# A change to a kernel

A Trainium2 kernel in raw Bass. Each change is traced through the code before it is run; then its result is given, and at the end why.

## The inputs

From the reference program:

~~~python
kernel_name = 'mk_adaln_ffn_d1_seqx_r2_ff45a4'
~~~

The reference program's inputs, by name, type and shape:

~~~text
x: float32 [32, 128, 2048]
cond_128: float32 [32, 128]
fside_S_0: float32 [128]
L0_cond_weight: float32 [128, 32, 9]
L0_cond_c_weight: float32 [128, 128]
L0_ffn_gate: float32 [8, 16]
L0_ffn_kernel: float32 [2048, 2048]
L0_ffn_bias: float32 [2048]
L0_ffn_lora_A: float32 [16, 32, 2048]
L0_ffn_lora_B: float32 [16, 2048, 32]
L0_ffn_lora_A_shared: float32 [32, 2048]
L0_ffn_lora_B_shared: float32 [2048, 32]
~~~

## The kernel

This version passes the check below. Parts that the changes do not touch are left out, as marked.

~~~python
from contextlib import ExitStack
import concourse.bass as bass
from concourse import mybir
F32 = mybir.dt.float32
F32R = mybir.dt.float32r
ALU = mybir.AluOpType
AX_X = mybir.AxisListType.X
P = 128
NS, CH, L = 32, 128, 2048
GR, TAPS = 4, 9
GC = CH // GR
S4 = 4
WIN = 16
HALF = L // 2
NCH = WIN // 2
XW = P + 2
NB, RANK, NL = 8, 32, 16
R2 = 2 * RANK
R8 = P // NL
RK = RANK // R8
# ... lines 21 to 30 stand in the diff
TAPS_OF = [(2, 1, 1, 0, 12, 0), (5, 0, 2, 0, 4, 12), (3, 2, 1, 0, 12, 4), (1, 0, 1, 4, 12, 0), (4, 3, 1, 0, 8, 8),
           (0, 3, 0, 8, 12, 0)]
GROUPS = (2, 0, 3, 1)
OUTER = (5, 0)
def build(nc, x, cond, conv_bias, conv_w, c_weight, gate, W, ffn_bias, lora_A, lora_B, lora_As, lora_Bs, out):
    def dram(name, shape, dt=F32):
        return nc.dram_tensor(name, shape, dt, kind="Internal").ap()
    ctx_d = dram("ctx_d", (NS, CH))
    mixed_A = dram("mixed_A", (2, P, NB, RK, NCH * R8))
    mixed_B = dram("mixed_B", (NB * R8, RK, L))
    shared_B = dram("shared_B", (RANK, L))
    part_1 = dram("part_1", (NP, P, P))
    part_2 = dram("part_2", (NP, P, P))
    ax_first = dram("ax_first", (NP, P, P))
# ... lines 45 to 50 stand in the diff
    with ExitStack() as ctx:
        def sb(name, shape, dt=F32):
            return ctx.enter_context(nc.sbuf_tensor(name, shape, dt))
        def sem(name):
            return ctx.enter_context(nc.semaphore(name))
        w_hi = sb("w_hi", [P, SLOTS, HALF], F32R)
        w_lo = sb("w_lo", [P, SLOTS, HALF], F32R)
        y_t = sb("y_t", [P, 2, NCH, 2, P], F32R)
        st = sb("st", [P, 4, HALF])
        g = sb("g", [P, 8, HALF])
        x_raw = sb("x_raw", [P, L])
        x_q = sb("x_q", [P, GR, S4, XW])
        x_hi = sb("x_hi", [P, GR, S4, XW], F32R)
        x_lo = sb("x_lo", [P, GR, S4, XW], F32R)
        cw = sb("cw", [P, 2, GR, 3, P], F32R)
        b_raw = sb("b_raw", [P, HALF])
        b_hi = sb("b_hi", [P, HALF], F32R)
        b_two = sb("b_two", [P, HALF], F32R)
        a_raw = sb("a_raw", [P, NCH * RANK])
        as_sb = sb("as_sb", [P, 2, NCH, RANK])
# ... lines 71 to 77 left out
        ax_hl = sb("ax_hl", [P, 2, 2, P], F32R)
# ... lines 79 to 82 left out
        acc = ctx.enter_context(nc.psum_tensor("acc", [P, 2, 2, 512], F32))
        cps = ctx.enter_context(nc.psum_tensor("cps", [P, 4, 512], F32))
        W_v = W.rearrange("(w t) (c m) -> c t w m", t=WIN, m=HALF)
        B11, B12 = W_v[0, 0:NCH], W_v[1, 0:NCH]
        B21, B22 = W_v[0, NCH:WIN], W_v[1, NCH:WIN]
# ... lines 88 to 90 left out
        acc_flat = [acc[:, b].rearrange("p a n -> p (a n)") for b in range(2)]
        y_conv = g[:, 0:2, :].rearrange("p a (k o) -> p (a k) o", o=P)
        y_in_buf = [g[:, 2 + b] for b in range(2)]
        xres = [g[:, 4 + b] for b in range(2)]
        stage = [g[:, 6 + b] for b in range(2)]
        u2_buf = [g[:, b] for b in range(2)]
        other = [x_raw[:, b * HALF:(b + 1) * HALF] for b in range(2)]
# ... lines 98 to 100 left out
        ax_ps = cps[:, 2, 0:2 * P]
        ax_words = ax_hl[:].bitcast(F32)
        axd_words = axd_hl[:].bitcast(F32)
# ... lines 104 to 109 stand in the diff
        bias_bc = b_raw[0:NS, 544:672]
        ctx_sum = b_raw[0:NS, 672:800]
# ... lines 112 to 173 left out
        bias_ready = sem("bias_ready")
# ... lines 175 to 184 left out
        form_in = sem("form_in")
        form_done = sem("form_done")
        form_out = sem("form_out")
        t_in = [sem(f"t_in{k}") for k in range(4)]
        w_hi_ready = sem("w_hi_ready")
        w_lo_ready = sem("w_lo_ready")
        w_used = sem("w_used")
# ... lines 192 to 199 left out
        x_lo_ready = sem("x_lo_ready")
        cb_in = [sem("cb_in0"), sem("cb_in1")]
        conv_done = sem("conv_done")
# ... lines 203 to 208 left out
        other_in = [sem("other_in0"), sem("other_in1")]
        diff_ready = sem("diff_ready")
        s_out = [sem("s_out0"), sem("s_out1")]
        y_in = [sem("y_in0"), sem("y_in1")]
        y_hi_ready = sem("y_hi_ready")
        y_lo_ready = sem("y_lo_ready")
# ... lines 215 to 233 left out
        axd_out = sem("axd_out")
        axs_in = [sem("axs_in0"), sem("axs_in1")]
        b_in = sem("b_in")
# ... lines 237 to 242 stand in the diff
        evac_dve = sem("evac_dve")
        evac_u = sem("evac_u")
        stage_in = [sem("stage_in0"), sem("stage_in1")]
        stage_out = [sem("stage_out0"), sem("stage_out1")]
        xres_in = [sem("xres_in0"), sem("xres_in1")]
        pre_added = sem("pre_added")
        u2_in = [sem("u2_in0"), sem("u2_in1")]
        u4_out = [sem("u4_out0"), sem("u4_out1")]
# ... lines 251 to 255 left out
        def has_conv(u):
            return u < NU and u // NP in (0, 2)
# ... lines 258 to 267 left out
        def diff_index(u):
            return (NP if u // NP == 6 else 0) + u % NP
# ... lines 270 to 273 left out
        def lora_index(u):
            return LORA_PHASES.index(u // NP) * NP + u % NP
# ... lines 276 to 281 left out
        def b_index(u):
            return lora_index(u) // 2
# ... lines 284 to 291 left out
        def _(sp):
# ... lines 293 to 316 left out
            def load_t(f, c):
                k = NCH * f + c
                if k >= 4:
                    sp.wait_ge(w_lo_ready, k - 3)
# ... lines 321 to 326 stand in the diff
                    sp.wait_ge(a_lo_ready, ax_index(u) // 2)
# ... lines 328 to 380 left out
            def load_b(u):
                f, b = u // NP, u % NP // 2
                n = b_index(u)
                cols = slice(0, HALF) if f in (1, 4) else slice(HALF, L)
                if n >= 1:
                    sp.wait_ge(b_lo_ready, n)
                if f == 1 and b == 0:
                    sp.wait_ge(bmix_out, 16 * NP)
                    sp.wait_ge(bs_out, 64)
                if f == 4 and b == 0:
                    sp.wait_ge(y_lo_ready, 3 * NP)
                    sp.wait_ge(s_out[1], 16 * NP)
                for rows in (0, R2):
                    sp.dma_start(b_raw[rows:rows + RANK, :], mixed_B.rearrange("(b r) k m -> b k r m", b=NB)[b][:, :, cols]
                                 ).then_inc(b_in, 16)
                if b == 0 and f != 6:
                    for rows in (RANK, R2 + RANK):
                        sp.dma_start(b_raw[rows:rows + RANK, :], shared_B[:, cols]).then_inc(bsh_in, 16)
# ... lines 399 to 415 left out
            def store_stage(u):
                f, p, b = u // NP, u % NP, u % 2
                if f == 0:
                    sp.wait_ge(evac_act, u + 1)
                else:
                    sp.wait_ge(evac_dve, u - NP + 1)
                dst = {0: E1_d[p], 1: out[2 * p][:, 0:HALF], 2: U2_d[p], 3: U3_d[p], 4: out[2 * p + 1][:, 0:HALF],
                       5: out[2 * p + 1][:, HALF:L], 6: out[2 * p][:, HALF:L]}[f]
                sp.dma_start(dst, stage[b]).then_inc(stage_out[b], 16)
# ... lines 425 to 461 left out
            store_y(1)
# ... lines 463 to 469 stand in the diff
                    store_part(pu)
                if pf == 1:
                    sp.wait_ge(ax_ready, ax_index(pu) + 1)
                    sp.dma_start(ax_first[pu % NP], ax[:]).then_inc(ax1_out, 16)
                if f == 2:
                    for i, (ready, buf, dst) in enumerate(((s1_ready, s1_buf, S1_d), (s2_ready, s2_buf, S2_d))):
                        sp.wait_ge(ready, p + 1)
                        sp.dma_start(dst[p], buf).then_inc(s_out[i], 16)
# ... lines 478 to 515 left out
                if u == NP - 1:
                    sp.wait_ge(y_lo_ready, NP)
                    sp.wait_ge(yc_out[0], 16 * NP)
                    sp.dma_start(Bs_raw.rearrange("p (k r) -> p k r", r=RANK),
                                 lora_Bs.rearrange("(k p) r -> p k r", p=P)).then_inc(bs_raw_in, 16)
                if u == NP:
# ... lines 522 to 530 stand in the diff
                    store_stage(pu)
                if pf == 4:
                    sp.wait_ge(ax_lo_ready, final_index(pu) + 1)
                    sp.dma_start(axs_2[pu % NP], ax_words[:, pu % 2]).then_inc(axs_out[pu % 2], 16)
                    sp.wait_ge(axd_lo_ready, pu % NP + 1)
                    sp.dma_start(axs_d[pu % NP], axd_words).then_inc(axd_out, 16)
# ... lines 537 to 559 left out
                if pf == 5:
                    sp.wait_ge(evac_u, pu - 5 * NP + 1)
# ... lines 562 to 572 stand in the diff
            V = nc.gpsimd
            V.memset(ident[:], 0.0).then_inc(id_ready, 1)
# ... lines 575 to 577 left out
            for j in range(NCH):
# ... lines 579 to 581 left out
                else:
                    pool.wait_ge(form_out, 64 * j)
                for i, quarter in enumerate((B11, B12, B21, B22)):
                    V.dma_start(g[:, 2 + i], quarter[j]).then_inc(form_in, 16)
# ... lines 586 to 591 stand in the diff
            def split_t(f, c):
                k = NCH * f + c
                act.wait_ge(t_in[k % 4], 16 * (k // 4 + 1))
                if f >= 2 and c < 3:
                    act.wait_ge(main_done, NP * (f - 1))
# ... lines 597 to 602 stand in the diff
            def x_rearrange(v):
                act.wait_ge(x_in, 16 * (v + 1))
                x_split_wait(act, v - 1)
                for gr in range(2):
                    for r in range(S4):
                        ins = x_rearrange_one(gr, r)
                ins.then_inc(xq_act, 1)
# ... lines 610 to 617 left out
            def y_hi(u):
# ... lines 619 to 632 left out
                else:
                    act.wait_ge(y_in[b], 16 * (y_index(u) // 2 + 1))
                    src = y_in_buf[b]
                A.copy(y_buf[b][:, :, 0, :], src.rearrange("p (k o) -> p k o", o=P)).then_inc(y_hi_ready, 1)
            def a_split(u):
# ... lines 638 to 641 left out
                if p == 0:
                    if f == 0:
                        act.wait_ge(as_copied, 1)
                    A.copy(a_parts[:, :, RANK:R2], as_sb[:, 1 if f in (1, 4) else 0]).then_inc(as_hi_ready, 1)
                act.wait_ge(a_in, 16 * (a // 2 + 1))
                A.copy(a_parts[:, :, 0:RANK].rearrange("p c (k r) -> p c k r", k=RK), a_in_order).then_inc(a_hi_ready, 1)
            def b_split(u):
# ... lines 649 to 655 stand in the diff
                act.wait_ge(bias_in, 32 * (half + 1))
                if half == 0:
                    act.wait_ge(btwo_zero, 1)
                else:
                    act.wait_ge(lora_done, 2 * NP)
                A.copy(b_two[R2:R2 + 1, :], x_raw[R2:R2 + 1, 0:HALF])
                A.copy(b_two[R2 + RANK:R2 + RANK + 1, :], x_raw[R2 + RANK:R2 + RANK + 1, 0:HALF]).then_inc(bias_hi_ready, 1)
            def rearrange_0(i, rows):
                gr = GROUPS[i]
                for r in rows:
                    ins = A.copy(x_q[r * GC:(r + 1) * GC, gr, :, 1:1 + P],
# ... lines 667 to 757 left out
            act.wait_ge(conv_done, 4 * 2)
# ... lines 759 to 763 left out
            y_hi(1)
# ... lines 765 to 771 stand in the diff
                    act.wait_ge(main_done, u)
                    if pu >= 2:
                        act.wait_ge(stage_out[pu % 2], 16 * (pu // 2))
                    else:
                        act.wait_ge(amix_out[pu % 2], 16 * 2)
                    A.copy(stage[pu % 2], acc_flat[pu % 2]).then_inc(evac_act, 1)
                if u == 1:
                    x_rearrange(3)
                if in_lora(pu) and pu % 2 == 0:
# ... lines 781 to 789 stand in the diff
                    a_split(0)
                if u > 1 and next_x(u) is not None:
                    x_rearrange(next_x(u))
                if has_conv(u + 2):
                    x_split(conv_index(u + 2))
                if has_conv(u + 1):
# ... lines 796 to 809 left out
                if f in (1, 4):
# ... lines 811 to 814 left out
                    if n >= 2:
                        act.wait_ge(lora_done, n - 1)
                    if f == 4 and p >= 2:
                        act.wait_ge(axs_out[u % 2], 16 * (p // 2))
                    A.copy(ax_hl[:, u % 2, 0, :], ax[:])
                    A.copy(ax_hl[0:R2, u % 2, 1, :], ax[0:R2, :]).then_inc(ax_hi_ready, 1)
                if f == 4:
                    act.wait_ge(axd_ready, p + 1)
                    if p >= 1:
# ... lines 824 to 838 stand in the diff
            def split_t(f, c):
                k = NCH * f + c
# ... lines 841 to 846 stand in the diff
                for gr in range(2, GR):
                    x_rearrange_group(gr)
            def x_rearrange_group(gr):
                for r in range(S4):
                    ins = V.tensor_copy(x_q[r * GC:(r + 1) * GC, gr, :, 1:1 + P],
                                        x_raw[gr * GC:(gr + 1) * GC, r:L:S4].rearrange("p (w j) -> p j w", j=S4))
                if gr == GR - 1:
                    ins.then_inc(xq_dve, 1)
# ... lines 855 to 905 left out
            def difference(u):
                b = u % 2
                dve.wait_ge(y_in[b], 16 * (y_index(u) // 2 + 1))
                dve.wait_ge(other_in[b], 16 * (diff_index(u) // 2 + 1))
                V.tensor_tensor(y_in_buf[b], y_in_buf[b], other[b], ALU.subtract).then_inc(diff_ready, 1)
# ... lines 911 to 936 left out
            def b_split(u):
                dve.wait_ge(b_hi_ready, b_index(u) + 1)
                V.tensor_tensor(b_two[0:R2, :], b_raw[0:R2, :], b_hi[0:R2, :].bitcast(F32), ALU.subtract
                                ).then_inc(b_lo_ready, 1)
            def bias_lo(half):
                dve.wait_ge(bias_hi_ready, half + 1)
                row = slice(R2 + RANK, R2 + RANK + 1)
                V.tensor_tensor(b_two[row, :], x_raw[row, 0:HALF], b_two[row, :].bitcast(F32), ALU.subtract
                                ).then_inc(bias_ready, 1)
            def pre_add(u):
                b, n = u % 2, lora_index(u)
                dve.wait_ge(stage_in[b], 16 * ((u - NP) // 2 + 1))
                dve.wait_ge(xres_in[b], 16 * (n // 2 + 1))
                V.tensor_tensor(stage[b], stage[b], xres[b], ALU.add).then_inc(pre_added, 1)
            def evac(u):
                b = u % 2
# ... lines 953 to 958 stand in the diff
                V.tensor_tensor(stage[b], acc_flat[b], stage[b], ALU.add).then_inc(evac_dve, 1)
            def sum_ax(u):
# ... lines 961 to 963 left out
                V.tensor_tensor(ax_tmp[:], ax_ps, ax_tmp[:], ALU.add).then_inc(ax_both, 1)
# ... lines 965 to 1092 left out
            for j in range(2):
                for row in (R2, R2 + RANK):
                    ins = V.tensor_copy(ax_hl[row:row + 1, j, 1, :], ax_tmp[row:row + 1, P:2 * P])
# ... lines 1096 to 1102 left out
            copy_turned_A(6)
            copy_turned_A(7)
# ... lines 1105 to 1111 stand in the diff
                    difference(u + 1)
                if pf in (2, 3):
                    evac(pu)
                if pf in (1, 4):
                    n = final_index(pu)
                    dve.wait_ge(ax_hi_ready, n + 1)
                    V.tensor_tensor(ax_hl[R2:P, pu % 2, 0, :], ax[R2:P, :], ax_hl[R2:P, pu % 2, 0, :].bitcast(F32),
                                    ALU.subtract).then_inc(ax_lo_ready, 1)
                if pf == 4:
                    dve.wait_ge(axd_hi_ready, pu % NP + 1)
                    V.tensor_tensor(axd_hl[R2:P, 0, :], ax_diff[R2:P, :], axd_hl[R2:P, 0, :].bitcast(F32), ALU.subtract
                                    ).then_inc(axd_lo_ready, 1)
                if in_lora(pu):
                    if pu % 2 == 0:
                        b_split(pu)
# ... lines 1127 to 1135 stand in the diff
                    dve.wait_ge(x_in, 16 * (next_x(u) + 1))
                    x_split_wait(dve, next_x(u) - 1)
                    x_rearrange_group(2)
                    if not has_conv(u + 1):
                        x_rearrange_group(3)
                if has_conv(u + 1):
# ... lines 1142 to 1144 left out
                if has_conv(u + 1) and (u + 1) // NP == 2:
                    sums(u + 1)
                if has_conv(u + 2):
                    x_split(conv_index(u + 2))
# ... lines 1149 to 1158 stand in the diff
                    sum_ax(0)
                if f in AX_PHASES:
# ... lines 1161 to 1163 left out
                for j, half in FORM_AT.get(u, ()):
                    form(j, half)
                if u < NP:
# ... lines 1167 to 1181 stand in the diff
            def apart(v, i):
                gr = GROUPS[i]
                pe.wait_ge(evac_act if v < NP else evac_dve, v - 2 + i // 2)
                for blk, row, col, k0, k1, t0 in TAPS_OF:
                    if blk in OUTER:
                        n = 0 if t0 == 0 else 256
                        ins = T.matmul(acc[:, (v + 1 + i // 2) % 2, i % 2, n:n + 256], x_hi[:, gr, row, col:col + P],
                                       cw_both[:, :, gr, k0 * GC:k1 * GC], start=True, stop=True)
                ins.then_inc(conv_done, 1)
            def conv(v):
                for i, gr in enumerate(GROUPS):
# ... lines 1193 to 1230 left out
                    if v == 0 and i == 1:
                        pe.wait_ge(rows_ready, 2)
                        pe.wait_ge(ctx_ready, 1)
                        for j in range(2):
                            ins = T.matmul(acc[:, 0, 0, 256 + j * CH:256 + (j + 1) * CH], one_row[j], ctx_sum,
                                           start=True, stop=True)
                        ins.then_inc(ctx_spread, 1)
            def lora(u):
                n, b = lora_index(u), u % 2
                f, p = u // NP, u % NP
                pe.wait_ge(b_lo_ready, n // 2 + 1)
                pe.wait_ge(bias_ready, 1 if f in (1, 4) else 2)
                if f in (1, 4):
                    pe.wait_ge(ax_lo_ready, final_index(u) + 1)
                else:
                    pe.wait_ge(axs_in[b], 16 * ((u - 5 * NP) // 2 + 1))
# ... lines 1247 to 1253 stand in the diff
                pe.wait_ge(a_lo_ready, a // 2 + 1)
# ... lines 1255 to 1258 left out
                elif u == 2 * NP - 1:
                    pe.wait_ge(y_evac, 4 * NP + 1)
                for c in range(NCH):
                    ins = T.matmul(ax_ps, a_parts[:, c, :], y_buf[b][:, c].rearrange("p h r -> p (h r)"),
# ... lines 1263 to 1310 left out
            def product(u):
# ... lines 1312 to 1325 left out
                for c in range(NCH):
                    k = NCH * f + c
                    if u == 0 and c == 4:
                        pe.wait_ge(y_lo_ready, 1)
                    if p == 0:
                        pe.wait_ge(w_lo_ready, k + 1)
                    for part, wt in ((0, w_hi), (0, w_lo), (1, w_hi)):
                        for m in range(2):
# ... lines 1334 to 1344 stand in the diff
                        ax_part(0)
                    if f in AX_PHASES and (u == 1 and c == 5 or u >= 2 and c == 3):
# ... lines 1347 to 1349 left out
                    if c == 5 and u == NP - 1:
                        pe.wait_ge(bs_raw_in, 16)
                        for k4 in range(4):
                            ins = T.transpose(cps[:, 3, k4 * P:(k4 + 1) * P], Bs_raw[:, k4 * P:(k4 + 1) * P], ident[:])
# ... lines 1354 to 1385 left out
            turn_lora_B(0)
# ... lines 1387 to 1399 stand in the diff
    import numpy as np
# ... lines 1401 to 1412 left out
~~~

## The check

Each version is built for the chip and then run in the instruction-level simulator with its race detector on. The run must end, and the outputs must be finite and agree with the reference within bounds. A version can fail by a data race, a semaphore race, a deadlock, NaN or inf, wrong values, a read of memory that it has not written, or a refusal by the build. The simulator fills memory that was never written with NaN and refuses most reads of bytes that still belong to an earlier tile.

## Change 1, to the kernel above

~~~diff
--- before.py
+++ after.py
@@ -21,10 +21,22 @@
 NP = NS // 2
 SLOTS = 11
 NU = 7 * NP
+QU = 6 * NP
+QS = NP // 2
 NV = NS
 LORA_PHASES = (1, 4, 5, 6)
 AX_PHASES = (0, 1, 3, 4)
 EARLY_SPLIT = {5: 0, 8: 1, 11: 2}
+PAIR_AT = {2: (0,), 3: (1,), 4: (2,), 5: (3,), 6: (4,), 8: (5,), 10: (6,), 12: (7,), 13: (8,), 14: (9,), 15: (10, 11)}
+PAIR_SPLIT = {5: 0, 7: 1, 9: 2, 11: 3, 12: 4, 13: 5}
+EV_P1, EV_P2, EV_P6, EV_L11, EV_P5, EV_P7, EV_L22, EV_P3, EV_L12, EV_P4, EV_L21 = range(1, 12)
+EVS = 11
+EV_OF = (EV_P1, EV_P2, EV_P6, EV_P5, EV_P7, EV_P3, EV_P4)
+SUMS = (("E1", 0, 0), ("U2", 0, 1), ("P5", 0, 1), ("P5", 1, 1), ("U3", 1, 1), ("U3", 1, 0))
+SUMS_E1, SUMS_U2, SUMS_P5, SUMS_P5B, SUMS_U3B, SUMS_U3 = range(1, 7)
+ADDS = ((EV_L11, 0, 0, SUMS_E1), (EV_L22, 1, 1, SUMS_U3B), (EV_L12, 0, 1, SUMS_P5), (EV_L21, 1, 0, SUMS_U3))
+NADD = len(ADDS)
+YS = 5
 STAGE_AT = {2: (0,), 3: (1,), 4: (2, 3), 6: (4,), 9: (5,), 12: (6,)}
 FORM_AT = {u: ((j, 0), (j, 1)) for u, j in ((2, 0), (11, 5), (12, 6), (13, 7))} | {
     u: (((u - 1) // 2, (u - 1) % 2),) for u in range(3, 11)}
@@ -45,6 +57,7 @@
     axs_2 = dram("axs_2", (NP, P, 2, P))
     axs_d = dram("axs_d", (NP, P, 2, P))
     T4_d, T5_d, T6_d, T7_d = (dram(n, (NCH, P, HALF)) for n in ("T4", "T5", "T6", "T7"))
+    V4_d, V5_d, V6_d, V7_d = (dram(n, (NCH // 2, P, 512)) for n in ("V4", "V5", "V6", "V7"))
     A11_d, A12_d, A22_d = (dram(n, (NP, P, HALF)) for n in ("A11", "A12", "A22"))
     A21_d, S1_d, S2_d = (dram(n, (NP, P, HALF)) for n in ("A21", "S1", "S2"))
     E1_d, U2_d, U3_d, U4_d = (dram(n, (NP, P, HALF)) for n in ("E1", "U2", "U3", "U4"))
@@ -104,6 +117,25 @@
         cw_hi, cw_lo = cw[:, 0], cw[:, 1]
         cw_strip = [w.rearrange("p g d m -> p g (d m)") for w in (cw_hi, cw_lo)]
         cw_both = cw[:].rearrange("p a g d m -> p a g (d m)")
+        xq_flat = x_q[:].rearrange("p a b c -> p (a b c)")
+        xh_flat, xl_flat = (t[:].rearrange("p a b c -> p (a b c)") for t in (x_hi, x_lo))
+        cw_flat = cw[:].rearrange("p a g d m -> p (a g d m)")
+        pair_w = [(w_hi[:, k], w_lo[:, k]) for k in (4, 5, 6)] + [
+            (xh_flat[:, k * HALF:(k + 1) * HALF], xl_flat[:, k * HALF:(k + 1) * HALF]) for k in range(2)] + [
+            (cw_flat[:, 0:HALF], cw_flat[:, HALF:2 * HALF])] + [(w_hi[:, k], w_lo[:, k]) for k in (7, 8, 9, 10, 0, 1, 2, 3)]
+        y_part = [cw_flat[:, 2 * HALF:3 * HALF].rearrange("p (c h o) -> p c h o", h=2, o=P)] + [
+            y_t[:, b, h * 4:(h + 1) * 4] for b in range(2) for h in range(2)]
+        s_one, s_two = (xq_flat[:, k * 512:(k + 1) * 512] for k in range(2))
+        pass_sum_buf = {"E1": xq_flat[:, 1024:1536], "U2": xq_flat[:, 1536:2048], "U3": xq_flat[:, 1024:1536],
+                        "P5": as_sb[:].rearrange("p h k r -> p (h k r)")}
+        part_src = [y_in_buf[0][:, 0:512], y_in_buf[0][:, 512:HALF], s_two, s_one, s_one, s_two,
+                    y_in_buf[1][:, 512:HALF]]
+        V1, V3 = B22[0:4][:, :, 0:512], B22[4:8][:, :, 512:HALF]
+        V2 = B22[4:8][:, :, 0:512]
+        PAIR_SRC = [V1, V2, V6_d, V5_d, V7_d, V3, V4_d]
+        pass_bank = {EV_P1: cps[:, 0, :], EV_L11: cps[:, 1, :], EV_P6: cps[:, 2, :], EV_P5: cps[:, 3, :],
+                     EV_P7: acc[:, 0, 0, :], EV_L22: acc[:, 0, 1, :], EV_L12: acc[:, 1, 0, :], EV_L21: acc[:, 1, 1, :]}
+        pass_out = [[g[:, 6], g[:, 0]], [g[:, 7], g[:, 1]]]
         wraw = b_raw[:, 0:GC * TAPS].rearrange("p (i k) -> p k i", k=TAPS)
         cw_raw = b_raw[:, 288:416]
         cond_raw = b_raw[0:NS, 416:544]
@@ -237,6 +269,13 @@
         bsh_in = sem("bsh_in")
         b_hi_ready = sem("b_hi_ready")
         b_lo_ready = sem("b_lo_ready")
+        sums_ready = sem("sums_ready")
+        pass_ev = sem("pass_ev")
+        pass_copied = sem("pass_copied")
+        pass_u = sem("pass_u")
+        pass_summed = sem("pass_summed")
+        pass_added = sem("pass_added")
+        pass_pre = sem("pass_pre")
         main_done = sem("main_done")
         lora_done = sem("lora_done")
         evac_act = sem("evac_act")
@@ -321,6 +360,44 @@
                 if f == 2 and c == 0:
                     sp.wait_ge(form_out, 64 * NCH)
                 sp.dma_start(st[:, k % 4], T_SRC[f][c]).then_inc(t_in[k % 4], 16)
+            def load_pair(n):
+                k = NCH * 6 + n
+                i, j = divmod(n, 2)
+                sp.wait_ge(w_lo_ready, k - 3)
+                sp.wait_ge(form_out, 64 * (NCH + 4))
+                sp.dma_start(st[:, k % 4].rearrange("p (c m) -> p c m", m=512),
+                             PAIR_SRC[i][2 * j:2 * j + 2].rearrange("c p m -> p c m")).then_inc(t_in[k % 4], 16)
+            def load_pass_out(q, j):
+                u = QU + 2 * q + j
+                p = u % NP
+                if q == 0:
+                    sp.wait_ge(pre_added, lora_index(u) - 1)
+                else:
+                    sp.wait_ge(pass_pre, 2 * (q - 1) + j + 1)
+                sp.dma_start(xres[j], x[2 * p][:, HALF:L]).then_inc(xres_in[j], 16)
+                if q >= 2:
+                    sp.wait_ge(stage_out[j], 16 * (QU // 2) + 32 * (q - 1))
+                elif j == 0:
+                    sp.wait_ge(stage_out[q], 16 * (QU // 2))
+                else:
+                    sp.wait_ge(u4_out[q], 16 * (NP // 2))
+                sp.wait_ge(u4_out[p % 2], 16 * (p // 2 + 1))
+                sp.dma_start(pass_out[q % 2][j], U4_d[p]).then_inc(stage_in[j], 16)
+            def load_pass_y(u):
+                q, j = divmod(u - QU, 2)
+                if j == 0:
+                    sp.wait_ge(sums_ready, 4 * q)
+                    sp.wait_ge(y_lo_ready, QU + 7 * (q - 1) + 2)
+                else:
+                    sp.wait_ge(y_lo_ready, QU + 7 * q)
+                sp.dma_start(y_in_buf[j], A12_d[u % NP]).then_inc(y_in[j], 16)
+                sp.wait_ge(diff_ready, diff_index(u) - 1)
+                sp.dma_start(other[j], S2_d[u % NP]).then_inc(other_in[j], 16)
+            def store_pass(q, n):
+                j, h = ADDS[n][1:3]
+                sp.wait_ge(pass_added, NADD * q + n + 1)
+                sp.dma_start(out[2 * (2 * q + j)][:, HALF + h * 512:HALF + (h + 1) * 512],
+                             pass_out[q % 2][j][:, h * 512:(h + 1) * 512]).then_inc(stage_out[j], 16)
             def load_a(u):
                 f, b = u // NP, u % NP // 2
                 if ax_index(u) >= 1:
@@ -463,7 +540,7 @@
             store_mixed_A(1, 0)
             store_mixed_A(1, 1)
             load_a(0)
-            for u in range(1, NU):
+            for u in range(1, QU):
                 f, p = u // NP, u % NP
                 pu, pf = u - 1, (u - 1) // NP
                 if u >= 2 and pf in (0, 3):
@@ -522,9 +599,12 @@
                     sp.wait_ge(bmix_copied, NP)
                     sp.dma_start(mixed_B.rearrange("p k (q m) -> q p k m", m=P)[NP - 1],
                                  b_stage.rearrange("p (k m) -> p k m", k=RK)).then_inc(bmix_out, 16)
-                if f + 1 < 7:
+                if f + 1 < 6:
                     for c in STAGE_AT.get(p, ()):
                         load_t(f + 1, c)
+                elif p < NP - 1:
+                    for n in PAIR_AT.get(p, ()):
+                        load_pair(n)
                 if u + 1 in range(2 * NP, 3 * NP):
                     load_a11(u + 1)
                 if early(pu):
@@ -562,11 +642,44 @@
                     sp.dma_start(U4_d[pu % NP], u2_buf[pu % 2]).then_inc(u4_out[pu % 2], 16)
                 if in_lora(pu):
                     store_stage(pu)
-                if f + 1 < 7 and p == NP - 1:
+                if f + 1 < 6 and p == NP - 1:
                     load_t(f + 1, NCH - 1)
-            store_stage(NU - 1)
+            load_b(QU)
+            for j in range(2):
+                load_pass_out(0, j)
+            for n in PAIR_AT[NP - 1]:
+                load_pair(n)
+            for q in range(QS):
+                u = QU + 2 * q
+                if q >= 1:
+                    store_pass(q - 1, 3)
+                if q + 1 < QS:
+                    load_pass_y(u + 2)
+                for j in range(2):
+                    if q == 0:
+                        sp.wait_ge(lora_done, lora_index(u + j) - 1)
+                    else:
+                        sp.wait_ge(pass_ev, EVS * (q - 1) + (EV_L12, EV_L21)[j])
+                    sp.wait_ge(axd_out, 16 * NP)
+                    sp.dma_start(ax_words[:, j], axs_d[(u + j) % NP]).then_inc(axs_in[j], 16)
+                if q == 0:
+                    for n in (12, 13):
+                        load_pair(n)
+                    sp.wait_ge(evac_u, NP)
+                    sp.dma_start(U4_d[NP - 1], u2_buf[1]).then_inc(u4_out[1], 16)
+                    store_stage(QU - 1)
+                if q + 1 < QS:
+                    for j in range(2):
+                        load_pass_out(q + 1, j)
+                    load_pass_y(u + 3)
+                store_pass(q, 0)
+                if q + 1 < QS:
+                    load_b(u + 2)
+                store_pass(q, 1)
+                store_pass(q, 2)
+            store_pass(QS - 1, 3)
             for b in range(2):
-                sp.wait_ge(stage_out[b], 16 * (NU // 2))
+                sp.wait_ge(stage_out[b], 16 * (QU // 2) + 32 * QS)
                 sp.wait_ge(u4_out[b], 16 * (NP // 2))
         @block.gpsimd
         def _(pool):
@@ -586,6 +699,43 @@
                 for i, (buf, dst) in enumerate(((5, T7_d), (3, T5_d), (2, T6_d), (4, T4_d))):
                     pool.wait_ge(form_done, 4 * j + i + 1)
                     V.dma_start(dst[j], g[:, buf]).then_inc(form_out, 16)
+            b11, b12, b21, b22 = (xq_flat[:, k * 512:(k + 1) * 512] for k in range(4))
+            pool.wait_ge(x_lo_ready, 2 * (NV - 1))
+            for c in range(NCH // 2):
+                if c >= 1:
+                    pool.wait_ge(form_out, 64 * (NCH + c))
+                V.dma_start(xq_flat[:, 0:HALF], B22[c]).then_inc(form_in, 16)
+                V.dma_start(xq_flat[:, HALF:2 * HALF], B22[c + 4]).then_inc(form_in, 16)
+                pool.wait_ge(form_in, 64 * NCH + 32 * (c + 1))
+                V.tensor_tensor(b22, b22, b12, ALU.subtract).then_inc(form_done, 1)
+                V.tensor_tensor(b12, b12, b11, ALU.subtract).then_inc(form_done, 1)
+                pool.wait_ge(form_done, 4 * NCH + 4 * c + 2)
+                V.tensor_tensor(b11, b22, b11, ALU.add).then_inc(form_done, 1)
+                pool.wait_ge(form_done, 4 * NCH + 4 * c + 3)
+                V.tensor_tensor(b21, b21, b11, ALU.subtract).then_inc(form_done, 1)
+                pool.wait_ge(form_done, 4 * NCH + 4 * c + 4)
+                for src, dst in ((b22, V7_d), (b12, V5_d), (b11, V6_d), (b21, V4_d)):
+                    V.dma_start(dst[c], src).then_inc(form_out, 16)
+            def pass_residual(q):
+                for j in range(2):
+                    pool.wait_ge(stage_in[j], 16 * ((QU + 2 * q + j - NP) // 2 + 1))
+                    pool.wait_ge(xres_in[j], 16 * (lora_index(QU + 2 * q + j) // 2 + 1))
+                    V.tensor_tensor(pass_out[q % 2][j], pass_out[q % 2][j], xres[j], ALU.add).then_inc(pass_pre, 1)
+            pass_residual(0)
+            for q in range(QS):
+                for n, (what, j, h) in enumerate(SUMS):
+                    half = pass_out[q % 2][j][:, h * 512:(h + 1) * 512]
+                    if what in ("E1", "P5"):
+                        pool.wait_ge(pass_copied, 2 * q + (1 if what == "E1" else 2))
+                    else:
+                        pool.wait_ge(pass_u, 2 * q + (1 if what == "U2" else 2))
+                    if n == 0:
+                        pool.wait_ge(pass_pre, 2 * q + 2)
+                    else:
+                        pool.wait_ge(pass_summed, len(SUMS) * q + n)
+                    V.tensor_tensor(half, half, pass_sum_buf[what], ALU.add).then_inc(pass_summed, 1)
+                if q + 1 < QS:
+                    pass_residual(q + 1)
         @block.scalar
         def _(act):
             A = nc.scalar
@@ -597,6 +747,39 @@
                 if f >= 1 and c >= 3:
                     act.wait_ge(w_used, 5 * (f - 1) + c - 2)
                 A.copy(w_hi[:, k % SLOTS], st[:, k % 4]).then_inc(w_hi_ready, 1)
+            def split_pair(n):
+                k = NCH * 6 + n
+                act.wait_ge(t_in[k % 4], 16 * (k // 4 + 1))
+                if n < 3:
+                    act.wait_ge(main_done, 5 * NP)
+                elif n < 6:
+                    act.wait_ge(conv_done, 4 * NV)
+                elif n < 13:
+                    act.wait_ge(w_used, 5 * 5 + n - 5)
+                else:
+                    act.wait_ge(main_done, QU)
+                A.copy(pair_w[n][0], st[:, k % 4]).then_inc(w_hi_ready, 1)
+            def hi_part(n):
+                q, i = divmod(n, 7)
+                if n >= YS:
+                    act.wait_ge(pass_ev, EVS * ((n - YS) // 7) + EV_OF[(n - YS) % 7])
+                elif n == 0:
+                    act.wait_ge(conv_done, 4 * NV)
+                else:
+                    act.wait_ge(main_done, QU - 1 if n < 3 else QU)
+                if i in (0, 1, 6):
+                    act.wait_ge(diff_ready, NP + 2 * q + (2 if i == 6 else 1))
+                else:
+                    act.wait_ge(sums_ready, 4 * q + {2: 2, 3: 1, 5: 3, 4: 4}[i])
+                A.copy(y_part[n % YS][:, :, 0, :], part_src[i].rearrange("p (k o) -> p k o", o=P)).then_inc(y_hi_ready, 1)
+            def pass_copy(q, what):
+                ev = EV_P1 if what == "E1" else EV_P5
+                act.wait_ge(pass_ev, EVS * q + ev)
+                if q >= 1:
+                    act.wait_ge(pass_summed, len(SUMS) * (q - 1) + (SUMS_U3 if what == "E1" else SUMS_P5B))
+                elif what == "E1":
+                    act.wait_ge(form_out, 64 * (NCH + 4))
+                A.copy(pass_sum_buf[what], pass_bank[ev]).then_inc(pass_copied, 1)
             def x_rearrange_one(gr, r):
                 return A.copy(x_q[r * GC:(r + 1) * GC, gr, :, 1:1 + P],
                               x_raw[gr * GC:(gr + 1) * GC, r:L:S4].rearrange("p (w j) -> p j w", j=S4))
@@ -649,7 +832,9 @@
                 n = lora_index(u)
                 act.wait_ge(b_in, 32 * (n // 2 + 1))
                 act.wait_ge(bsh_in, {1: 32, 4: 64, 5: 96, 6: 96}[u // NP])
-                if n >= 1:
+                if u > QU:
+                    act.wait_ge(pass_ev, EVS * ((u - QU) // 2))
+                elif n >= 1:
                     act.wait_ge(lora_done, n)
                 A.copy(b_hi[:], b_raw[:]).then_inc(b_hi_ready, 1)
             def bias_hi(half):
@@ -765,7 +950,7 @@
             copy_mixed_A(7)
             copy_turn(0)
             copy_mixed_B(0)
-            for u in range(1, NU):
+            for u in range(1, QU):
                 f, p = u // NP, u % NP
                 pu, pf = u - 1, (u - 1) // NP
                 if pf == 0:
@@ -781,9 +966,9 @@
                     b_split(pu)
                 if f in AX_PHASES and p % 2 == 0 and p > 0:
                     a_split(u)
-                if u + 1 < NU and not has_conv(u + 1):
+                if u + 1 < QU and not has_conv(u + 1):
                     y_hi(u + 1)
-                if f + 1 < 7 and p == NP - 1 and not has_conv(u + 1):
+                if f + 1 < 6 and p == NP - 1 and not has_conv(u + 1):
                     split_t(f + 1, 3)
                     split_t(f + 1, 4)
                 if u == 1:
@@ -824,15 +1009,45 @@
                         act.wait_ge(axd_out, 16 * p)
                     A.copy(axd_hl[:, 0, :], ax_diff[:])
                     A.copy(axd_hl[0:R2, 1, :], ax_diff[0:R2, :]).then_inc(axd_hi_ready, 1)
-                if f + 1 < 7 and p in EARLY_SPLIT:
+                if f + 1 < 6 and p in EARLY_SPLIT:
                     split_t(f + 1, EARLY_SPLIT[p])
+                if f == 5 and p in PAIR_SPLIT:
+                    split_pair(PAIR_SPLIT[p])
                 if u < NP:
                     copy_mixed_B(u)
-                if f + 1 < 7 and p == NP - 1:
+                if f + 1 < 6 and p == NP - 1:
                     for c in range(3 if has_conv(u + 1) else 5, NCH):
                         if c == NCH - 1 and f + 1 in AX_PHASES:
                             a_split(u + 1)
                         split_t(f + 1, c)
+            hi_part(0)
+            split_pair(6)
+            hi_part(1)
+            split_pair(7)
+            hi_part(2)
+            split_pair(8)
+            for q in range(QS):
+                n = 7 * q
+                b_split(QU + 2 * q)
+                if q == 0:
+                    hi_part(3)
+                    split_pair(9)
+                hi_part(n + 4)
+                pass_copy(q, "E1")
+                if q == 0:
+                    split_pair(10)
+                    split_pair(11)
+                hi_part(n + 5)
+                if q == 0:
+                    split_pair(12)
+                    split_pair(13)
+                hi_part(n + 6)
+                if q + 1 < QS:
+                    hi_part(n + 7)
+                pass_copy(q, "P5")
+                if q + 1 < QS:
+                    for i in range(8, 11):
+                        hi_part(n + i)
         @block.vector
         def _(dve):
             V = nc.vector
@@ -841,6 +1056,52 @@
                 dve.wait_ge(w_hi_ready, k + 1)
                 V.tensor_tensor(w_lo[:, k % SLOTS], st[:, k % 4], w_hi[:, k % SLOTS].bitcast(F32), ALU.subtract
                                 ).then_inc(w_lo_ready, 1)
+            def split_pair(n):
+                k = NCH * 6 + n
+                dve.wait_ge(w_hi_ready, k + 1)
+                V.tensor_tensor(pair_w[n][1], st[:, k % 4], pair_w[n][0].bitcast(F32), ALU.subtract).then_inc(w_lo_ready, 1)
+            def lo_part(n):
+                dve.wait_ge(y_hi_ready, QU + n + 1)
+                V.tensor_tensor(y_part[n % YS][:, :, 1, :], part_src[n % 7].rearrange("p (k o) -> p k o", o=P),
+                                y_part[n % YS][:, :, 0, :].bitcast(F32), ALU.subtract).then_inc(y_lo_ready, 1)
+            def pass_sums(q, which):
+                a11, a12 = y_in_buf[0][:, 0:512], y_in_buf[0][:, 512:HALF]
+                a21, a22 = y_in_buf[1][:, 0:512], y_in_buf[1][:, 512:HALF]
+                if which == 0:
+                    dve.wait_ge(diff_ready, NP + 2 * q + 2)
+                    if q == 0:
+                        dve.wait_ge(form_out, 64 * (NCH + 4))
+                    else:
+                        dve.wait_ge(y_lo_ready, QU + 7 * (q - 1) + 6)
+                    V.tensor_tensor(s_one, a21, a22, ALU.add).then_inc(sums_ready, 1)
+                    dve.wait_ge(sums_ready, 4 * q + 1)
+                    V.tensor_tensor(s_two, s_one, a11, ALU.subtract).then_inc(sums_ready, 1)
+                elif which == 1:
+                    dve.wait_ge(sums_ready, 4 * q + 2)
+                    dve.wait_ge(y_lo_ready, QU + 7 * q + 3)
+                    V.tensor_tensor(s_two, a12, s_two, ALU.subtract).then_inc(sums_ready, 1)
+                else:
+                    dve.wait_ge(y_lo_ready, QU + 7 * q + 4)
+                    V.tensor_tensor(s_one, a11, a21, ALU.subtract).then_inc(sums_ready, 1)
+            def pass_us(q, what):
+                if what == "U2":
+                    dve.wait_ge(pass_ev, EVS * q + EV_P6)
+                    dve.wait_ge(pass_copied, 2 * q + 1)
+                    if q >= 1:
+                        dve.wait_ge(pass_summed, len(SUMS) * (q - 1) + SUMS_U2)
+                        dve.wait_ge(pass_u, 2 * q)
+                    V.tensor_tensor(pass_sum_buf["U2"], pass_bank[EV_P6], pass_sum_buf["E1"], ALU.add).then_inc(pass_u, 1)
+                else:
+                    dve.wait_ge(pass_ev, EVS * q + EV_P7)
+                    dve.wait_ge(pass_u, 2 * q + 1)
+                    dve.wait_ge(pass_summed, len(SUMS) * q + SUMS_E1)
+                    V.tensor_tensor(pass_sum_buf["U3"], pass_bank[EV_P7], pass_sum_buf["U2"], ALU.add).then_inc(pass_u, 1)
+            def pass_add(q, n):
+                ev, j, h, last = ADDS[n]
+                dve.wait_ge(pass_ev, EVS * q + ev)
+                dve.wait_ge(pass_summed, len(SUMS) * q + last)
+                half = pass_out[q % 2][j][:, h * 512:(h + 1) * 512]
+                V.tensor_tensor(half, pass_bank[ev], half, ALU.add).then_inc(pass_added, 1)
             def x_rearrange(v):
                 dve.wait_ge(x_in, 16 * (v + 1))
                 x_split_wait(dve, v - 1)
@@ -953,6 +1214,8 @@
                 if in_lora(u):
                     dve.wait_ge(lora_done, lora_index(u) + 1)
                     dve.wait_ge(pre_added, lora_index(u) + 1)
+                    if u == QU - 1:
+                        dve.wait_ge(main_done, QU)
                 else:
                     dve.wait_ge(main_done, u + 1)
                     dve.wait_ge(stage_in[b], 16 * ((u - NP) // 2 + 1))
@@ -1105,7 +1368,14 @@
             turn_lo(0)
             y_lo(1)
             copy_mixed_B(0)
-            for u in range(1, NU):
+            def evac_u4(pu):
+                i = pu - 5 * NP
+                dve.wait_ge(lora_done, lora_index(pu) + 1)
+                if pu == QU - 1:
+                    dve.wait_ge(main_done, QU)
+                dve.wait_ge(u2_in[pu % 2], 16 * (i // 2 + 1))
+                V.tensor_tensor(u2_buf[pu % 2], acc_flat[pu % 2], u2_buf[pu % 2], ALU.add).then_inc(evac_u, 1)
+            for u in range(1, QU):
                 f, p = u // NP, u % NP
                 pu, pf = u - 1, (u - 1) // NP
                 if u + 1 < NU and (u + 1) // NP in (3, 6):
@@ -1127,9 +1397,9 @@
                     pre_add(pu)
                 if f in AX_PHASES and p % 2 == 0 and p > 0:
                     a_split(u)
-                if u + 1 < NU and not has_conv(u + 1):
+                if u + 1 < QU and not has_conv(u + 1):
                     y_lo(u + 1)
-                if f + 1 < 7 and p == NP - 1 and not has_conv(u + 1):
+                if f + 1 < 6 and p == NP - 1 and not has_conv(u + 1):
                     split_t(f + 1, 3)
                     split_t(f + 1, 4)
                 if next_x(u) is not None:
@@ -1149,10 +1419,7 @@
                 if has_conv(u + 1):
                     y_lo(u + 1)
                 if pf == 5:
-                    i = pu - 5 * NP
-                    dve.wait_ge(lora_done, lora_index(pu) + 1)
-                    dve.wait_ge(u2_in[pu % 2], 16 * (i // 2 + 1))
-                    V.tensor_tensor(u2_buf[pu % 2], acc_flat[pu % 2], u2_buf[pu % 2], ALU.add).then_inc(evac_u, 1)
+                    evac_u4(pu)
                 if in_lora(pu):
                     evac(pu)
                 if u == 1:
@@ -1167,15 +1434,66 @@
                     copy_mixed_B(u)
                 if u in (NP - 1, 5 * NP):
                     bias_lo(0 if u == NP - 1 else 1)
-                if f + 1 < 7 and p in EARLY_SPLIT:
+                if f + 1 < 6 and p in EARLY_SPLIT:
                     split_t(f + 1, EARLY_SPLIT[p])
-                if f + 1 < 7 and p == NP - 1:
+                if f == 5 and p in PAIR_SPLIT:
+                    split_pair(PAIR_SPLIT[p])
+                if f + 1 < 6 and p == NP - 1:
                     for c in range(3 if has_conv(u + 1) else 5, NCH):
                         if c == NCH - 1 and f + 1 in AX_PHASES:
                             a_split(u + 1)
                         split_t(f + 1, c)
-            pre_add(NU - 1)
-            evac(NU - 1)
+            lo_part(0)
+            split_pair(6)
+            lo_part(1)
+            difference(QU + 1)
+            pass_sums(0, 0)
+            split_pair(7)
+            lo_part(2)
+            pass_sums(0, 1)
+            split_pair(8)
+            for q in range(QS):
+                n, u = 7 * q, QU + 2 * q
+                more = q + 1 < QS
+                if q >= 1:
+                    pass_add(q - 1, 3)
+                b_split(u)
+                if q == 0:
+                    lo_part(3)
+                    pass_sums(0, 2)
+                    split_pair(9)
+                lo_part(n + 4)
+                if q == 0:
+                    split_pair(10)
+                    split_pair(11)
+                    pre_add(QU - 1)
+                    evac_u4(QU - 1)
+                lo_part(n + 5)
+                if q == 0:
+                    split_pair(12)
+                    split_pair(13)
+                lo_part(n + 6)
+                if more:
+                    difference(u + 2)
+                pass_us(q, "U2")
+                if q == 0:
+                    evac(QU - 1)
+                pass_add(q, 0)
+                if more:
+                    lo_part(n + 7)
+                    lo_part(n + 8)
+                    difference(u + 3)
+                pass_us(q, "U3")
+                if more:
+                    pass_sums(q + 1, 0)
+                    lo_part(n + 9)
+                    pass_sums(q + 1, 1)
+                pass_add(q, 1)
+                if more:
+                    lo_part(n + 10)
+                    pass_sums(q + 1, 2)
+                pass_add(q, 2)
+            pass_add(QS - 1, 3)
         @block.tensor
         def _(pe):
             T = nc.tensor
@@ -1247,7 +1565,7 @@
                 for part, moving in ((0, b_hi), (1, b_two)):
                     for m in range(2):
                         ins = T.matmul(acc[:, b, m, :], ax_hl[:, b, part, :], moving[:, m * 512:(m + 1) * 512],
-                                       start=False, stop=(part == 1))
+                                       start=False, stop=(part == 1 and u < QU - 1))
                 ins.then_inc(lora_done, 1)
             def ax_part(u):
                 a, b = ax_index(u), u % 2
@@ -1334,11 +1652,13 @@
                             ins = T.matmul(acc[:, b, m, :], y_buf[b][:, c, part, :],
                                            wt[:, k % SLOTS, m * 512:(m + 1) * 512],
                                            start=(c == 0 and part == 0 and wt is w_hi),
-                                           stop=(c == NCH - 1 and part == 1 and f not in LORA_PHASES))
+                                           stop=(c == NCH - 1 and part == 1 and (f not in LORA_PHASES or u == QU - 1)))
                     if c == NCH - 1:
                         ins.then_inc(main_done, 1)
-                    elif p == NP - 1 and c < 5 and f + 1 < 7:
+                    elif p == NP - 1 and c < (7 if f == 5 else 5):
                         ins.then_inc(w_used, 1)
+                    if u == QU - 1 and c == 6:
+                        lora(u)
                     if c == (4 if u == NP + 1 else 2) and in_lora(u - 1):
                         lora(u - 1)
                     if u == 1 and c == 2:
@@ -1387,13 +1707,70 @@
             turn_A(6)
             turn_A(7)
             mix_B(0)
-            for u in range(1, NU):
+            def pass_product(q, i, ev, joined=False):
+                n = 7 * q + i
+                pe.wait_ge(y_lo_ready, QU + n + 1)
+                for c in range(NCH // 2):
+                    k = 2 * i + c // 2
+                    if q == 0:
+                        pe.wait_ge(w_lo_ready, NCH * 6 + k + 1)
+                    cols = slice(c % 2 * 512, (c % 2 + 1) * 512)
+                    for part, h in ((0, 0), (0, 1), (1, 0)):
+                        ins = T.matmul(pass_bank[ev], y_part[n % YS][:, c, part, :], pair_w[k][h][:, cols],
+                                       start=(c == 0 and part == 0 and h == 0),
+                                       stop=(c == NCH // 2 - 1 and part == 1 and not joined))
+                ins.then_inc(pass_ev, 1)
+            def pass_lora(q, j, h, ev, alone=False):
+                u = QU + 2 * q + j
+                pe.wait_ge(b_lo_ready, b_index(u) + 1)
+                pe.wait_ge(bias_ready, 2)
+                pe.wait_ge(axs_in[j], 16 * ((u - 5 * NP) // 2 + 1))
+                for part, moving in ((0, b_hi), (1, b_two)):
+                    ins = T.matmul(pass_bank[ev], ax_hl[:, j, part, :], moving[:, h * 512:(h + 1) * 512],
+                                   start=(alone and part == 0), stop=(part == 1))
+                ins.then_inc(pass_ev, 1)
+            def one_pass(q):
+                if q >= 1:
+                    pe.wait_ge(pass_copied, 2 * (q - 1) + 1)
+                pass_product(q, 0, EV_P1)
+                if q >= 1:
+                    pe.wait_ge(pass_added, NADD * (q - 1) + 1)
+                pass_product(q, 1, EV_L11, joined=True)
+                if q >= 1:
+                    pe.wait_ge(pass_u, 2 * (q - 1) + 1)
+                pass_product(q, 2, EV_P6)
+                pass_lora(q, 0, 0, EV_L11)
+                if q >= 1:
+                    pe.wait_ge(pass_copied, 2 * (q - 1) + 2)
+                pass_product(q, 3, EV_P5)
+                if q >= 1:
+                    pe.wait_ge(pass_u, 2 * (q - 1) + 2)
+                else:
+                    pe.wait_ge(evac_dve, QU - NP - 1)
+                    pe.wait_ge(evac_u, NP - 1)
+                pass_product(q, 4, EV_P7)
+                if q >= 1:
+                    pe.wait_ge(pass_added, NADD * (q - 1) + 2)
+                pass_lora(q, 1, 1, EV_L22, alone=True)
+                if q >= 1:
+                    pe.wait_ge(pass_added, NADD * (q - 1) + 3)
+                else:
+                    pe.wait_ge(evac_dve, QU - NP)
+                    pe.wait_ge(evac_u, NP)
+                pass_product(q, 5, EV_L12, joined=True)
+                pass_lora(q, 0, 1, EV_L12)
+                if q >= 1:
+                    pe.wait_ge(pass_added, NADD * q)
+                pass_product(q, 6, EV_L21, joined=True)
+                pass_lora(q, 1, 0, EV_L21)
+            for u in range(1, QU):
                 if has_conv(u + 1):
                     conv(conv_index(u + 1))
                 product(u)
                 if u < NP:
                     mix_B(u)
-            lora(NU - 1)
+            for q in range(QS):
+                one_pass(q)
 INPUTS = ["x", "cond_128", "fside_S_0", "L0_cond_weight", "L0_cond_c_weight", "L0_ffn_gate", "L0_ffn_kernel",
           "L0_ffn_bias", "L0_ffn_lora_A", "L0_ffn_lora_B", "L0_ffn_lora_A_shared", "L0_ffn_lora_B_shared"]
 def kernel(**inputs):
~~~

### Trace

1. The hunks, in order.
 - Constants: QU=96, QS=8, the PAIR_AT and PAIR_SPLIT schedules, EV_* 1 to 11, SUMS, ADDS, YS=5.
 - DRAM: V4_d to V7_d.
 - Views: pair_w over w_hi/w_lo, x_hi/x_lo and cw; y_part over cw and y_t; sums over x_q and as_sb; pass_bank over the eight PSUM banks; pass_out over g.
 - Semaphores: sums_ready and six pass_*.
 - SP: load_pair, load_pass_out, load_pass_y, store_pass; the loop stops at QU; a tail of QS passes follows.
 - Pool: forms V*_d, then residuals and sums.
 - ACT: split_pair, hi_part, pass_copy, tail.
 - DVE: split_pair, lo_part, pass_sums, pass_us, pass_add, evac_u4, tail.
 - PE: lora(95) moves inside product(95); pass_product, pass_lora, one_pass.

2. Do the event numbers match the PE's order? one_pass increments pass_ev after P1 (1), P2 into the L11 bank (2), P6 (3), lora L11 (4), P5 (5), P7 (6), L22 (7), P3 (8), L12 (9), P4 (10), L21 (11). `EV_P1, EV_P2, EV_P6, EV_L11, EV_P5, EV_P7, EV_L22, EV_P3, EV_L12, EV_P4, EV_L21 = range(1, 12)` gives the same list, so EVS = 11 is right.

3. Are the views in bounds? cw holds 2·4·3·128 = 3072 elements per partition, so `cw_flat[:, 2 * HALF:3 * HALF]` ends exactly at its end. x_hi holds 4·4·130 = 2080, enough for two halves of 1024. x_q uses at most 2048 of 2080. as_sb is 2·8·32 = 512, matching P5. These fit.

4. Is y_part reuse guarded? n=0 waits `conv_done` 128 for cw. n=1,2 lie in y_t slot 0, last read by product(94), and wait main_done 95. n=3,4 lie in slot 1 and wait 96. From n=5 the wait is on the pass event of n−5. Each slot has its last reader named.

5. Is ax_hl reuse guarded? For q=0, j=0 the wait is lora_done ≥ 48−1 = 47, which is lora(94), the last user of slot 0; for j=1 it is 48, lora(95). Later passes wait on EV_L12 and EV_L21, the last readers of slots 0 and 1.

6. How are the pairs loaded into the four st slots? load_pair(n) has k=48+n and waits `w_lo_ready` ≥ k−3 = 45+n, meaning pair n−4 is split. By PAIR_AT: n=0 to 3 load at p=2 to 5; n=4 at p=6 needs pair 0, split at p=5; n=5 at p=8 needs pair 1 (p=7); n=6 at p=10 needs pair 2 (p=9); n=7 at p=12 needs pair 3 (p=11); n=8 at p=13 needs pair 4 (p=12); n=9 at p=14 needs pair 5 (p=13). All those splits exist in the loop. The guard `elif p < NP - 1` leaves p=15 out, so pairs 10 and 11 load only in the tail, by `for n in PAIR_AT[NP - 1]`.

7. What stands before them on SP? The tail order is load_b(96), load_pass_out(0, 0), load_pass_out(0, 1), then load_pair(10), load_pair(11).
 load_b(96): n=48//2=24, waits b_lo_ready ≥ 24. DVE's b_split(94) is the 24th. It goes through.
 load_pass_out(0,0): `sp.wait_ge(pre_added, lora_index(u) - 1)` with lora_index(96)=3·16+0=48 asks for 47. The loop's last pre_add is for pu=94, lora_index 46, the 47th increment. It goes through. stage_out[0] ≥ 16·48 is met by the store of stage 94 in the loop.

8. load_pass_out(0,1): lora_index(97)=49, so the wait is pre_added ≥ 48. The 48th increment must be pre_add(95), index 47. Is it issued early enough? The DVE loop runs u up to 95 and calls `pre_add(pu)`, so it ends at pu=94. The only other printed call is in the DVE tail at q == 0:
 `split_pair(10)`, `split_pair(11)`, `pre_add(QU - 1)`, `evac_u4(QU - 1)`.
 So pre_add(95) sits behind split_pair(10) on the DVE queue.

9. What does split_pair(10) need? On DVE it waits `w_hi_ready` ≥ k+1 = 59. That increment comes from ACT's split_pair(10), which first waits `t_in[k % 4]`, k=58: t_in[2] ≥ 16·(14+1)=240. The loads into slot 2 are k=2, 6, …, 54, 58: fifteen. The fifteenth is load_pair(10) itself, and fourteen leave 224. Could another DMA raise t_in[2]? Only load_t and load_pair increment t_in in the printed lines, and load_t now stops at phase 5 (k=47). Pair 6 has k=54, so 224 is the ceiling before load_pair(10).

10. The cycle, then: SP at load_pass_out(0,1) waits for DVE's pre_add(95); DVE waits in split_pair(10) for ACT's w_hi copy; ACT waits in split_pair(10) for SP's load_pair(10), which follows the blocked wait. Each is an in-order instruction stream, and a `wait_ge` holds everything after it. Does in_lora admit some extra pre_add that would make the count 48 sooner? LORA_PHASES is (1, 4, 5, 6); phases 1, 4 and 5 give exactly 48 units up to u=95, the last being u=95 itself. No spare increment exists.

11. Might DVE never reach that point for another reason, or pass it? Before it: b_split(96) has its load; lo_part(3) and pass_sums(0,2) need hi_part(3), which needs main_done 96. Pairs 6 to 9 are loaded in the loop. The load of the y block for u=97 is in left-out lines. If it lacked, the block would come sooner and still hang, so the end is unchanged. PE cannot help: its passes at pairs 10 and 11 need w_lo_ready from the same DVE instructions. Pool's pass_residual(0) waits for xres_in[1], also behind SP.

12. The remaining places, briefly. b_two is rewritten only after `EVS * ((u - QU) // 2)`. The L12 and L21 banks of the first pass wait evac_dve 80 and evac_u 16, so the evacuations of unit 95 precede them. y_in_buf[0] reload waits sums_ready and the two y_lo parts that read it. No other fault is needed.

13. Weighing: the wait of load_pass_out(0,1) for 48 pre_adds is unreachable on every schedule, since the circle involves only in-order queues and exact counts. It is reached before any pass output is stored. The forecast is that the run stops in a deadlock at the start of the last phase.

Verdict before the run: it deadlocks (chance of passing: 3 in 100).

### Result

The version deadlocked.

~~~text
DeadlockException: Deadlock detected!
simulate(): machine quiescent with 11 timeline(s) still parked — deadlock:
  Core 0: ACT waits for SP, SP waits for DVE, DVE waits for ACT.
  Core 0: ACT is stuck at I-4449 (EventSemaphore, just before kernel.py:761): t_in2 (Sem164) is 224 and must be >= 240. SP I-1919 (DMACopy, kernel.py:368) would add 16, but comes 4 instructions after I-1913, where SP is stuck.
  Core 0: SP is stuck at I-1913 (DMACopy, kernel.py:377): pre_added (Sem243) is 47 and must be >= 48. DVE I-7911 (TensorTensor, kernel.py:1211) would add 1, but comes 3 instructions after I-7906, where DVE is stuck.
  Core 0: DVE is stuck at I-7906 (TensorTensor, kernel.py:1062): w_hi_ready (Sem166) is 58 and must be >= 59. ACT I-4450 (TensorCopy, kernel.py:761) would add 1, but comes 1 instruction after I-4449, where ACT is stuck; 3 more instructions would add to it.
  Core 0: PE is stuck at I-16851 (Matmult, kernel.py:1729): axs_in0 (Sem219) is 128 and must be >= 144. SP I-1930 (DMACopy, kernel.py:664) would add 16, but comes 11 instructions after I-1913, where SP is stuck; 7 more instructions would add to it.
  Core 0: PL is stuck at I-2379 (EventSemaphore, just before kernel.py:723): s
~~~

## Trying a fix

Step 10 found it: pre_added at 47 of 48, t_in2 at 224 of 240 and w_hi_ready at 58 of 59 are its three edges. Placing load_pair(10) and load_pair(11) before load_pass_out(0, 1) removes the SP edge and leaves every count and guard unchanged.

~~~diff
--- before.py
+++ after.py
@@ -646,8 +646,8 @@
                     load_t(f + 1, NCH - 1)
             load_b(QU)
+            for n in PAIR_AT[NP - 1]:
+                load_pair(n)
             for j in range(2):
                 load_pass_out(0, j)
-            for n in PAIR_AT[NP - 1]:
-                load_pair(n)
             for q in range(QS):
                 u = QU + 2 * q
~~~

The moved loads wait for w_lo_ready 55 and 56, the splits of pairs 6 and 7, which need nothing from load_pass_out. DVE then passes split_pair(11) and issues pre_add(95), so the 48th count arrives. Pairs 12 and 13 still precede the store of unit 95, which waits for evac(95). The pass tail has not run beyond this point, so a hidden race, a wrong count or numerical error remains the main risk. Chance of passing: 82 in 100.

The patched version passed the check.

The run confirms that the reordered SP loads end the deadlock and that no other checked fault appears; the patched version was not run on a chip. This cures the ring: each wait keeps its count and becomes reachable. It also puts `load_pass_out(0, 0)`, which was not blocked, behind the w_lo_ready waits of both pair loads, so that load now comes after the splits of pairs 6 and 7.

## Why change 1 failed

A wait holds everything later in its own in-order stream. A ring of such waits therefore has no schedule that supplies the missing counts. The code's queue order makes such a ring here, and the message shows it.

Before the change the order protected these lines. In the loop, SP issued `load_t(f + 1, NCH - 1)` at the end of u = 95, and `pre_add(95)` belonged to the DVE iteration u = 96, after the splits of phase 6 that those loads fed. Where SP then waited for `pre_added` is in left-out lines; that version passed the check.

A chip would hang too: the Trainium skill's page on debugging hangs gives an unsatisfiable set of semaphore waits as a cause.

The trace in hindsight. Steps 7 to 10 decided it, and their counts hold. One step is inexact. Step 11 says "Pool's pass_residual(0) waits for xres_in[1]"; `pass_residual` waits for `stage_in[j]` first, so by the code Pool meets stage_in[1] at j = 1 before it. Step 11 left the load for u = 97 open in left-out lines; DVE did get past `difference(QU + 1)`, and the patched version passed with those lines untouched.

To carry over. When a change adds or moves waits or the instructions that feed them on in-order queues, list for each wait the instruction that gives the last increment it needs. Check that neither that instruction nor anything ahead of it on its own queue needs, directly or through other queues, an instruction that comes after the wait on the waiting queue.
